# A change to a kernel

A Trainium2 kernel in Tile for eight cores. Each change is traced through the code before it is run; then its result is given, and at the end why.

## The inputs

From the reference program:

~~~python
kernel_name = 'mk_xattn_ffn_d2_seqx_r8_610894'
~~~

The reference program's inputs, by name, type and shape, before any split over the cores:

~~~text
x: bfloat16 [32, 128, 128]
ctx_1024: bfloat16 [32, 128, 128]
L0_xattn_Wq: bfloat16 [128, 128]
L0_xattn_bq: bfloat16 [128]
L0_xattn_Wk: bfloat16 [128, 128]
L0_xattn_bk: bfloat16 [128]
L0_xattn_Wv: bfloat16 [128, 128]
L0_xattn_bv: bfloat16 [128]
L0_xattn_Wo: bfloat16 [128, 128]
L0_xattn_bo: bfloat16 [128]
L0_ffn_gate_w: bfloat16 [8, 128]
L0_ffn_gate_b: bfloat16 [8]
L0_ffn_up_w: bfloat16 [8, 408, 128]
L0_ffn_up_b: bfloat16 [8, 408]
L0_ffn_gp_w: bfloat16 [8, 408, 128]
L0_ffn_gp_b: bfloat16 [8, 408]
L0_ffn_down_w: bfloat16 [8, 128, 408]
L0_ffn_down_b: bfloat16 [8, 128]
L1_xattn_Wq: bfloat16 [128, 128]
L1_xattn_bq: bfloat16 [128]
L1_xattn_Wk: bfloat16 [128, 128]
L1_xattn_bk: bfloat16 [128]
L1_xattn_Wv: bfloat16 [128, 128]
L1_xattn_bv: bfloat16 [128]
L1_xattn_Wo: bfloat16 [128, 128]
L1_xattn_bo: bfloat16 [128]
L1_ffn_wg: bfloat16 [8, 128]
L1_ffn_w1: bfloat16 [8, 256, 128]
L1_ffn_w3: bfloat16 [8, 256, 128]
L1_ffn_w2: bfloat16 [8, 128, 256]
~~~

## The kernel

This version passes the check below. Lines that stand in the diff are not repeated here, as marked.

~~~python
from contextlib import ExitStack
from concourse import mybir
from concourse.masks import make_identity
AF = mybir.ActivationFunctionType
OP = mybir.AluOpType
AX = mybir.AxisListType
ET = mybir.EngineType
BF = mybir.dt.bfloat16
FH = mybir.dt.float16
F32 = mybir.dt.float32
I32 = mybir.dt.int32
SH = ("core_a", "core_b", "hbm")
GROUPS = [list(range(8))]
EPS = 1e-5
QUAD_MAX = (10.9**2 * 128 / 144, 60.0**2 * 8 / 144)
SCALE = (1.0 / 128**0.5, 8.0**-0.5)
def input_shard_spec():
    s3 = (SH, None, None)
    return {
        "x": s3,
        "ctx_1024": s3,
        "L0_ffn_up_w": s3,
        "L0_ffn_gp_w": s3,
        "L0_ffn_down_w": s3,
        "L0_ffn_up_b": (SH, None),
        "L0_ffn_gp_b": (SH, None),
        "L1_ffn_w1": s3,
        "L1_ffn_w3": s3,
        "L1_ffn_w2": s3,
    }
def kernel(tc, ins, outs):
    nc = tc.nc
    out = outs[0] if hasattr(outs[0], "rearrange") else outs[0][:]
    ins = {k: v[:] if v.__class__.__name__ != "AP" else v for k, v in ins.items()}
    V, S, G, T = nc.vector, nc.scalar, nc.gpsimd, nc.tensor
    with ExitStack() as es:
        sb = es.enter_context(tc.sbuf_pool(name="sb", bufs=1))
        wk = es.enter_context(tc.sbuf_pool(name="wk", bufs=2))
        ps = es.enter_context(tc.psum_pool(name="ps", bufs=1))
        def big(shape=(128, 512), dtype=F32):
            return ps.tile(list(shape), dtype, tag="big", name="big", bufs=4)
        def yt(shape=(128, 512), dtype=F32):
            return ps.tile(list(shape), dtype, tag="y", name="y", bufs=2)
        def misc(shape=(128, 512), dtype=F32):
            return ps.tile(list(shape), dtype, tag="m", name="m", bufs=2)
        def scopy(o, i):
# ... lines 47 to 98 stand in the diff
            ld(nc.sync, brow[:, 4 + i, :], wname(1, "b" + n).unsqueeze(0))
# ... lines 100 to 135 stand in the diff
        GB = sb.tile([128, 8, 768], BF, name="GB")
        oall = sb.tile([128, 2, 8, 256], BF, name="oall")
        cc = es.enter_context(
            tc.collective(
                replica_groups=GROUPS, shared_outs=[GA[:], GB[:], oall[:, 0], oall[:, 1]], sems=4
            )
        )
        def allgather(k, dst, src):
            inc = cc.remote_dma_broadcast_einops(dst, src, remote_sem=cc.sems[k], repeat="R p f -> S p R f")
# ... lines 145 to 272 stand in the diff
                    op0=OP.subtract, op1=OP.mult,
                )
        def weigh(po, o):
            rd = wk.tile([128, 2, 16, 1], F32, name="rd")
            V.reciprocal(out=rd[:], in_=po[:, :, :, 8:9])
            V.tensor_tensor(
                out=o[:].rearrange("p b (h d) -> p (b h) d", d=8),
                in0=po[:, :, :, 0:8].rearrange("p b h d -> p (b h) d"),
# ... lines 281 to 350 stand in the diff
                                KT[l][32 * s : 32 * s + 32, kb : kb + 128],
                            )
                        mx = wk.tile([128, 4, 1], F32, name="smx")
                        V.tensor_reduce(out=mx[:], in_=sc[:], axis=AX.X, op=OP.max)
                        d = wk.tile([128, 4, 128], F32, name="sd")
# ... lines 356 to 398 stand in the diff
            for t in range(2):
                V.max(out=mx[:, t, :], in_=lg[:, t, :])
            mid = wk.tile([128, 2, 1], F32, name="mid")
            V.tensor_tensor(out=mid[:], in0=mx[:, :, 0:1], in1=mx[:, :, 1:2], op=OP.add)
            d = wk.tile([128, 2, 8], F32, name="gd")
# ... lines 404 to 422 stand in the diff
                for c, (hh, w) in enumerate(parts[e]):
                    for t in range(2):
                        mm(y[:, e, t, :], hh[:, t * 128 : t * 128 + 128], w, e == 0 and c == 0 and t == 0, c == n - 1)
            if last is None:
# ... lines 427 to 433 stand in the diff
                    G.tensor_tensor(out=acc[:], in0=acc[:], in1=yw[:, e], op=OP.add)
            else:
                for t in range(2):
# ... lines 437 to 564 stand in the diff
~~~

## The check

Each version is built for the chip and then run in the instruction-level simulator with its race detector on. The run must end, and the outputs must be finite and agree with the reference within bounds. A version can fail by a data race, a semaphore race, a deadlock, NaN or inf, wrong values, a read of memory that it has not written, or a refusal by the build. The simulator fills memory that was never written with NaN and refuses most reads of bytes that still belong to an earlier tile. Tile gives a tile its slot at its first write; tiles of one tag take their slots in the order in which the code first writes them, while other ready work may be reordered; a deadlock over slots is found when the kernel is built.

## Change 1, to the kernel above

~~~diff
--- before.py
+++ after.py
@@ -47,52 +47,60 @@
             S.activation(out=o, in_=i, func=AF.Identity)
         def vcopy(o, i):
             V.tensor_copy(out=o, in_=i)
+        id32 = sb.tile([128, 128], F32, name="id32")
+        make_identity(nc, id32[:])
+        nhalf = sb.tile([128, 2], F32, name="nhalf")
+        G.memset(nhalf[:], -0.5)
+        warm = sb.tile([128, 1], F32, name="warm")
+        V.memset(warm[:], 0.0)
+        one127 = sb.tile([1, 128], BF, name="one127")
+        V.memset(one127[:], 0.0)
+        V.memset(one127[:, 127:128], 1.0)
+        ones = sb.tile([1, 128], BF, name="ones")
+        V.memset(ones[:], 1.0)
+        lft = sb.tile([32, 2, 128], BF, name="lft")
+        V.memset(lft[:], 0.0)
+        erow = sb.tile([1, 2, 416], BF, name="erow")
+        V.memset(erow[:, :, 408:416], 0.0)
         ctx = sb.tile([128, 2, 256], BF, name="ctx")
         x_sb = sb.tile([128, 2, 256], BF, name="x_sb")
         wall = sb.tile([128, 8, 128], BF, name="wall")
         brow = sb.tile([1, 8, 128], BF, name="brow")
-        erow = sb.tile([1, 2, 416], BF, name="erow")
         grow = sb.tile([1, 8], BF, name="grow")
         gnat = sb.tile([8, 2, 128], BF, name="gnat")
         gpn = sb.tile([128, 3, 128], BF, name="gpn")
         upn = sb.tile([128, 3, 128], BF, name="upn")
-        lft = sb.tile([32, 2, 128], BF, name="lft")
         dn = sb.tile([128, 408], BF, name="dn")
         dbr = sb.tile([8, 128], BF, name="dbr")
         w1n = sb.tile([128, 2, 128], BF, name="w1n")
         w3n = sb.tile([128, 2, 128], BF, name="w3n")
         w2n = sb.tile([128, 256], BF, name="w2n")
-        V.memset(lft[:], 0.0)
-        V.memset(erow[:], 0.0)
         def ld(eng, dst, src):
             eng.dma_start(out=dst, in_=src)
         def wname(l, n):
             return ins[f"L{l}_xattn_{n}"]
         def half_view(ap):
             return ap.rearrange("b s d -> (b s d)").rearrange("(h p f) -> p h f", h=2, p=128)
-        id32 = sb.tile([128, 128], F32, name="id32")
-        make_identity(nc, id32[:])
-        nhalf = sb.tile([128, 2], F32, name="nhalf")
-        G.memset(nhalf[:], -0.5)
         ld(nc.scalar, x_sb[:], half_view(ins["x"]))
         ld(nc.sync, ctx[:], half_view(ins["ctx_1024"]))
         ld(nc.scalar, wall[:, 0, :], wname(0, "Wq"))
         ld(nc.sync, wall[:, 1, :], wname(0, "Wk"))
-        for i in range(2):
-            ld(nc.gpsimd, brow[:, i, :], wname(0, "b" + "qk"[i]).unsqueeze(0))
+        ld(nc.gpsimd, brow[:, 0, :], wname(0, "bq").unsqueeze(0))
+        ld(nc.gpsimd, brow[:, 1, :], wname(0, "bk").unsqueeze(0))
+        ld(nc.scalar, wall[:, 2, :], wname(0, "Wv"))
         ld(nc.sync, gpn[:], ins["L0_ffn_gp_w"][0, 0:384, :].rearrange("(c p) d -> p c d", p=128))
         ld(nc.scalar, upn[:], ins["L0_ffn_up_w"][0, 0:384, :].rearrange("(c p) d -> p c d", p=128))
-        ld(nc.gpsimd, erow[:, 0, 0:408], ins["L0_ffn_gp_b"])
-        ld(nc.gpsimd, erow[:, 1, 0:408], ins["L0_ffn_up_b"])
-        ld(nc.sync, wall[:, 2, :], wname(0, "Wv"))
-        ld(nc.gpsimd, brow[:, 2, :], wname(0, "bv").unsqueeze(0))
+        ld(nc.sync, dn[:], ins["L0_ffn_down_w"][0])
         ld(nc.sync, lft[0:24, 0, :], ins["L0_ffn_gp_w"][0, 384:408, :])
         ld(nc.sync, lft[0:24, 1, :], ins["L0_ffn_up_w"][0, 384:408, :])
-        ld(nc.sync, dn[:], ins["L0_ffn_down_w"][0])
+        ld(nc.gpsimd, brow[:, 2, :], wname(0, "bv").unsqueeze(0))
+        ld(nc.sync, erow[:, 0, 0:408], ins["L0_ffn_gp_b"])
+        ld(nc.sync, erow[:, 1, 0:408], ins["L0_ffn_up_b"])
         ld(nc.sync, wall[:, 3, :], wname(0, "Wo"))
-        ld(nc.gpsimd, brow[:, 3, :], wname(0, "bo").unsqueeze(0))
+        ld(nc.sync, brow[:, 3, :], wname(0, "bo").unsqueeze(0))
         ld(nc.sync, gnat[:, 0, :], ins["L0_ffn_gate_w"])
         ld(nc.sync, grow[:], ins["L0_ffn_gate_b"].unsqueeze(0))
+        ld(nc.sync, dbr[:], ins["L0_ffn_down_b"])
         for i, n in enumerate("qkvo"):
             ld(nc.sync, wall[:, 4 + i, :], wname(1, "W" + n))
         for i, n in enumerate("qkvo"):
@@ -100,36 +108,25 @@
         ld(nc.sync, w1n[:], ins["L1_ffn_w1"][0].rearrange("(c p) d -> p c d", p=128))
         ld(nc.sync, w3n[:], ins["L1_ffn_w3"][0].rearrange("(c p) d -> p c d", p=128))
         ld(nc.sync, w2n[:], ins["L1_ffn_w2"][0])
-        ld(nc.sync, dbr[:], ins["L0_ffn_down_b"])
         ld(nc.sync, gnat[:, 1, :], ins["L1_ffn_wg"])
-        warm = sb.tile([128, 1], F32, name="warm")
-        V.memset(warm[:], 0.0)
         S.activation(out=warm[:], in_=warm[:], func=AF.Exp)
-        ident = sb.tile([128, 128], BF, name="ident")
-        V.tensor_copy(out=ident[:], in_=id32[:])
-        idh = sb.tile([128, 128], FH, name="idh")
-        G.tensor_copy(out=idh[:], in_=id32[:])
-        nident = sb.tile([128, 128], BF, name="nident")
-        V.tensor_scalar(out=nident[:], in0=id32[:], scalar1=-1.0, scalar2=None, op0=OP.mult)
-        blk = sb.tile([128, 16], F32, name="blk")
-        V.tensor_reduce(out=blk[:], in_=id32[:].rearrange("p (h d) -> p h d", d=8), axis=AX.X, op=OP.add)
-        strip4 = sb.tile([128, 4], F32, name="strip4")
-        V.tensor_reduce(out=strip4[:], in_=id32[:].rearrange("p (s r) -> p s r", s=4), axis=AX.X, op=OP.add)
         cmask = sb.tile([128, 4, 128], FH, name="cmask")
         V.memset(cmask[:], 0.0)
         for j in range(4):
             V.memset(cmask[:, j, :].rearrange("p (s j d) -> p s j d", s=4, j=4)[:, :, j, :], 1.0)
-        one127 = sb.tile([1, 128], BF, name="one127")
-        V.memset(one127[:], 0.0)
-        V.memset(one127[:, 127:128], 1.0)
-        ones = sb.tile([1, 512], BF, name="ones")
-        V.memset(ones[:], 1.0)
+        ident = sb.tile([128, 128], BF, name="ident")
+        V.tensor_copy(out=ident[:], in_=id32[:])
+        nident = sb.tile([128, 128], BF, name="nident")
+        V.tensor_scalar(out=nident[:], in0=id32[:], scalar1=-1.0, scalar2=None, op0=OP.mult)
+        idh = sb.tile([128, 128], FH, name="idh")
+        V.tensor_copy(out=idh[:], in_=id32[:])
+        blk = sb.tile([128, 16], F32, name="blk")
+        strip4 = sb.tile([128, 4], F32, name="strip4")
         xnA = [[sb.tile([128, 2, 128], FH, name=f"xnA{l}{h}") for h in range(2)] for l in range(2)]
         xnF = [[sb.tile([128, 2, 128], F32, name=f"xnF{l}{h}") for h in range(2)] for l in range(2)]
         for h in range(2):
             G.memset(xnA[0][h][:, :, 127:128], 1.0)
-            G.memset(xnA[1][h][:, :, 127:128], 1.0)
-            G.memset(xnF[0][h][:, :, 127:128], 1.0)
+        VA = [sb.tile([128, 4, 16, 9], FH, name=f"VA{l}") for l in range(2)]
         WA = sb.tile([128, 1344], FH, name="WA")
         WB = sb.tile([128, 768], BF, name="WB")
         GA = sb.tile([128, 8, 1344], FH, name="GA")
@@ -145,128 +142,178 @@
             cc.wait_inc(cc.sems[k], inc, acquire=[dst])
         def mm(o, l, r, start=True, stop=True):
             T.matmul(o, lhsT=l, rhs=r, start=start, stop=stop, skip_group_check=True)
+        def run(gen):
+            for _ in gen:
+                pass
+        bg = []
+        def tick(n=1):
+            for _ in range(n):
+                while bg:
+                    try:
+                        next(bg[0])
+                        break
+                    except StopIteration:
+                        bg.pop(0)
+        def flush(gen):
+            while any(b is gen for b in bg):
+                tick()
         def tr_centred(o, w, k, start):
             mm(o, w, ident[0:k, 0:k], start, False)
             mm(o, w[:, 127:128].broadcast_to([k, 128]), nident[0:k, 0:k], False, False)
         ctxT = sb.tile([128, 512], BF, name="ctxT")
-        pc = misc((128, 1024), BF)
-        for h in range(2):
-            for i in range(2):
-                o = (2 * h + i) * 128
-                T.transpose(pc[:, o : o + 128], ctx[:, h, i * 128 : i * 128 + 128], ident[:])
-        for h in range(2):
-            (scopy if h else vcopy)(
-                ctxT[:, h * 256 : h * 256 + 256].rearrange("p (b i q) -> p i b q", b=2, i=2),
-                pc[:, h * 256 : h * 256 + 256].rearrange("p (i b q) -> p i b q", b=2, i=2),
-            )
-        wT, WqM, KT, VA, unsafe, wo32 = [], [], [], [], [], None
-        def prep_qk(l):
-            wt = sb.tile([128, 3, 128], BF, name=f"wT{l}")
-            p = big((128, 4, 128))
-            mm(p[:, 3, :], one127[:], brow[:, 4 * l, :], True, False)
-            for i in range(2):
-                mm(p[:, i, :], wall[:, 4 * l + i, :], ident[:], False, False)
+        def prep_ctx():
+            pc = misc((128, 1024), BF)
+            for h in range(2):
+                for i in range(2):
+                    o = (2 * h + i) * 128
+                    T.transpose(pc[:, o : o + 128], ctx[:, h, i * 128 : i * 128 + 128], ident[:])
+            for h in range(2):
+                (scopy if h else vcopy)(
+                    ctxT[:, h * 256 : h * 256 + 256].rearrange("p (b i q) -> p i b q", b=2, i=2),
+                    pc[:, h * 256 : h * 256 + 256].rearrange("p (i b q) -> p i b q", b=2, i=2),
+                )
+        wT = [sb.tile([128, 3, 128], BF, name=f"wT{l}") for l in range(2)]
+        WqM = [sb.tile([128, 4, 128], FH, name=f"WqM{l}") for l in range(2)]
+        KT = [sb.tile([128, 512], FH, name=f"KT{l}") for l in range(2)]
+        woT = [sb.tile([128, 128], (F32, FH)[l], name=f"woT{l}") for l in range(2)]
+        fl = [sb.tile([1, 1], I32, name=f"fl{l}") for l in range(2)]
+        gateT = sb.tile([128, 2, 8], F32, name="gateT")
+        def prep_qk(l, alloc):
+            p = alloc((128, 4, 128))
+            for i in (1, 0):
+                mm(p[:, i, :], wall[:, 4 * l + i, :], ident[:], i == 1, False)
             tr_centred(p[:, 3, :], wall[:, 4 * l, :], 128, False)
-            wqm = sb.tile([128, 4, 128], FH, name=f"WqM{l}")
-            scopy(wt[:, 0:2, :], p[:, 0:2, :])
+            mm(p[:, 3, :], one127[:], brow[:, 4 * l, :], False, False)
+            yield
+            scopy(wT[l][:, 0:2, :], p[:, 0:2, :])
             V.tensor_tensor(
-                out=wqm[:], in0=p[:, 3:4, :].broadcast_to([128, 4, 128]), in1=cmask[:], op=OP.mult
-            )
-            pk = big()
-            mm(pk[:], brow[:, 4 * l + 1, :], ones[:], True, False)
-            mm(pk[:], wt[:, 1, :], ctxT[:], False, True)
-            kt = sb.tile([128, 512], FH, name=f"KT{l}")
-            vcopy(kt[:], pk[:])
-            wT.append(wt), WqM.append(wqm), KT.append(kt)
-        def prep_v(l):
+                out=WqM[l][:], in0=p[:, 3:4, :].broadcast_to([128, 4, 128]), in1=cmask[:], op=OP.mult
+            )
+            yield
+            pk = alloc()
+            mm(pk[:], brow[:, 4 * l + 1, :], ones[:, 0:1].broadcast_to([1, 512]), True, False)
+            mm(pk[:], wT[l][:, 1, :], ctxT[:], False, True)
+            yield
+            scopy(KT[l][:], pk[:])
+        def prep_v(l, alloc):
             p = misc((128, 128))
             mm(p[:], wall[:, 4 * l + 2, :], ident[:])
-            scopy(wT[l][:, 2, :], p[:])
-            p = big((128, 4, 128))
-            mm(p[:], ones[:, 0:128], brow[:, 4 * l + 2 : 4 * l + 3, :].broadcast_to([1, 4, 128]), True, False)
+            yield
+            vcopy(wT[l][:, 2, :], p[:])
+            V.memset(VA[l][:, :, :, 8:9], 1.0)
+            yield
+            p = alloc((128, 4, 128))
+            mm(p[:], ones[:], brow[:, 4 * l + 2 : 4 * l + 3, :].broadcast_to([1, 4, 128]), True, False)
             for b in range(4):
                 mm(p[:, b, :], ctxT[:, b * 128 : (b + 1) * 128], wT[l][:, 2, :], False, True)
-            va = sb.tile([128, 4, 16, 9], FH, name=f"VA{l}")
-            V.memset(va[:], 1.0)
-            vcopy(va[:, :, :, 0:8], p[:].rearrange("p b (h d) -> p b h d", d=8))
-            VA.append(va)
+            yield
+            vcopy(VA[l][:, :, :, 0:8], p[:].rearrange("p b (h d) -> p b h d", d=8))
         def prep_o(l):
             p = misc((128, 128))
             mm(p[:], wall[:, 4 * l + 3, :], ident[:])
-            t = sb.tile([128, 128], (F32, FH)[l], name=f"woT{l}")
-            vcopy(t[:], p[:])
-            return t
+            yield
+            vcopy(woT[l][:], p[:])
         def guard(l):
             k32 = wk.tile([128, 512], F32, name="k32")
             G.tensor_copy(out=k32[:], in_=KT[l][:])
             b16 = wk.tile([1, 128], BF, name="b16")
             V.tensor_scalar(out=b16[:], in0=brow[:, 4 * l, :], scalar1=1.0 / 16, scalar2=None, op0=OP.mult)
+            if l == 0:
+                V.tensor_reduce(out=blk[:], in_=id32[:].rearrange("p (h d) -> p h d", d=8), axis=AX.X, op=OP.add)
+            yield
             p = misc((128, 128))
             mm(p[:], brow[:, 4 * l, :], b16[:], True, False)
             mm(p[:], wT[l][:, 0, :], wT[l][:, 0, :], False, True)
+            yield
             g = wk.tile([128, 16, 8], F32, name="gq")
             V.tensor_tensor(
                 out=g[:], in0=p[:].rearrange("p (h d) -> p h d", d=8),
                 in1=blk[:].unsqueeze(2).broadcast_to([128, 16, 8]), op=OP.mult,
             )
-            u = yt()
+            yield
+            u = misc()
             mm(u[:], g[:].rearrange("p h d -> p (h d)"), k32[:])
+            yield
             prod = wk.tile([128, 512], F32, name="prod")
             V.tensor_tensor(out=prod[:], in0=u[:], in1=k32[:], op=OP.mult)
-            r = yt()
+            yield
+            r = misc()
             mm(r[0:16, :], blk[:], prod[:])
+            yield
             qm = wk.tile([16, 1], F32, name="qm")
             V.tensor_reduce(out=qm[:], in_=r[0:16, :], axis=AX.X, op=OP.max)
+            yield
             p = misc((128, 128))
             mm(p[0:1, 0:16], qm[:], id32[0:16, 0:16])
+            yield
             q1 = wk.tile([1, 1], F32, name="q1")
             V.tensor_reduce(out=q1[:], in_=p[0:1, 0:16], axis=AX.X, op=OP.max)
-            fl = sb.tile([1, 1], I32, name=f"fl{l}")
-            V.tensor_scalar(out=fl[:], in0=q1[:], scalar1=QUAD_MAX[l], scalar2=None, op0=OP.is_le)
-            unsafe.append(fl)
+            V.tensor_scalar(out=fl[l][:], in0=q1[:], scalar1=QUAD_MAX[l], scalar2=None, op0=OP.is_le)
         def prep_experts0():
-            for k, nat in ((0, gpn), (1, upn)):
-                p = big()
-                mm(p[:, 0:416], one127[:], erow[:, k, :], True, False)
-                for c in range(3):
-                    tr_centred(p[:, c * 128 : (c + 1) * 128], nat[:, c, :], 128, False)
-                tr_centred(p[:, 384:416], lft[:, k, :], 32, False)
-                (scopy if k else vcopy)(WA[:, 416 * k : 416 * k + 416], p[:, 0:416])
             dl = sb.tile([128, 4, 32], BF, name="dl")
             V.memset(dl[:], 0.0)
+            for k, nat in ((0, gpn), (1, upn)):
+                p = misc()
+                for c in range(3):
+                    tr_centred(p[:, c * 128 : (c + 1) * 128], nat[:, c, :], 128, c == 0)
+                    if c == 1:
+                        yield
+                tr_centred(p[:, 384:416], lft[:, k, :], 32, False)
+                mm(p[:, 0:416], one127[:], erow[:, k, :], False, False)
+                yield
+                vcopy(WA[:, 416 * k : 416 * k + 416], p[:, 0:416])
             vcopy(dl[:, :, 0:24], dn[:, 384:408].unsqueeze(1).broadcast_to([128, 4, 24]))
-            p = big()
+            p = misc()
             for c in range(3):
                 mm(p[:, c * 128 : (c + 1) * 128], dn[:, c * 128 : (c + 1) * 128], ident[:])
             mm(p[:, 384:512], dl[:].rearrange("p a b -> p (a b)"), ident[:])
-            scopy(WA[:, 832:1344], p[:])
+            yield
+            vcopy(WA[:, 832:1344], p[:])
             allgather(0, GA[:], WA[:])
         def prep_experts1():
-            p = big()
+            p = misc()
             for i, w in enumerate((w1n[:, 0, :], w1n[:, 1, :], w3n[:, 0, :], w3n[:, 1, :])):
                 mm(p[:, i * 128 : (i + 1) * 128], w, ident[:])
+            yield
             vcopy(WB[:, 0:512], p[:])
-            p = big()
+            yield
+            p = misc()
             for i in range(2):
                 mm(p[:, i * 128 : (i + 1) * 128], w2n[:, i * 128 : (i + 1) * 128], ident[:])
+            yield
             vcopy(WB[:, 512:768], p[:, 0:256])
             allgather(1, GB[:], WB[:])
-        gateT = sb.tile([128, 2, 8], F32, name="gateT")
         def prep_gates():
             p = misc((128, 16))
-            mm(p[:, 0:8], one127[:], grow[:], True, False)
-            tr_centred(p[:, 0:8], gnat[:, 0, :], 8, False)
+            tr_centred(p[:, 0:8], gnat[:, 0, :], 8, True)
+            mm(p[:, 0:8], one127[:], grow[:], False, False)
             mm(p[:, 8:16], gnat[:, 1, :], ident[0:8, 0:8], False, True)
+            yield
             vcopy(gateT[:].rearrange("p a b -> p (a b)"), p[:])
+            for h in range(2):
+                G.memset(xnA[1][h][:, :, 127:128], 1.0)
+                G.memset(xnF[0][h][:, :, 127:128], 1.0)
+        GL = sb.tile([128, 2, 8, 32], FH, name="GL")
+        DLM = sb.tile([128, 8, 128], FH, name="DLM")
+        def leftovers():
+            V.tensor_reduce(out=strip4[:], in_=id32[:].rearrange("p (s r) -> p s r", s=4), axis=AX.X, op=OP.add)
+            for k in range(2):
+                G.tensor_copy(out=GL[:, k, :, :], in_=GA[:, :, 384 + 416 * k : 416 + 416 * k])
+            for e in range(8):
+                G.tensor_scalar(
+                    out=DLM[:, e, :], in0=GA[:, e, 1216:1344], scalar1=strip4[:, e % 4 : e % 4 + 1], scalar2=1.0,
+                    op0=OP.mult, op1=OP.mult,
+                )
         def layernorm(xin, xn, cols):
-            mv = wk.tile([128, 2, 2], F32, name="ln_mv")
+            mv = wk.tile([128, 2, 2], F32, name="ln_mv", bufs=3)
             for t in range(2):
                 st = wk.tile([128, 6], F32, name="ln_st", bufs=4)
                 V.bn_stats(out=st[:], in_=xin[:, t, :])
                 V.bn_aggr(out=mv[:, t, :], in_=st[:])
-            rstd = wk.tile([128, 2], F32, name="ln_rstd")
+            rstd = wk.tile([128, 2], F32, name="ln_rstd", bufs=3)
             G.tensor_scalar(out=rstd[:], in0=mv[:, :, 1], scalar1=EPS, scalar2=0.0, op0=OP.add, op1=OP.add)
             G.tensor_tensor(out=rstd[:], in0=rstd[:], in1=nhalf[:], op=OP.pow)
+            yield
             for t in range(2):
                 V.tensor_scalar(
                     out=xn[:, t, 0:cols], in0=xin[:, t, 0:cols], scalar1=mv[:, t, 0:1], scalar2=rstd[:, t : t + 1],
@@ -281,70 +328,46 @@
                 in1=rd[:].rearrange("p b h o -> p (b h) o").broadcast_to([128, 32, 8]),
                 op=OP.mult,
             )
-        def queries(l, h, xin):
+        QM = [[sb.tile([128, 4, 2, 128], FH, name=f"QM{l}{h}") for h in range(2)] for l in range(2)]
+        def queries(l, h, xin, alloc):
             xn = xnA[l][h]
-            layernorm(xin, xn, 127)
+            yield from layernorm(xin, xn, 127)
+            yield
             p = misc((128, 1024), FH)
             for t in range(2):
                 T.transpose(p[:, t * 128 : t * 128 + 128], xn[:, t, :], idh[:])
+            yield
             xT = wk.tile([128, 2, 128], FH, name="xT")
             vcopy(
                 xT[:].rearrange("p b (i q) -> p i b q", i=2),
                 p[:, 0:256].rearrange("p (i b q) -> p i b q", i=2, b=2),
             )
             xT = xT[:].rearrange("p b q -> p (b q)")
-            qm = sb.tile([128, 4, 2, 128], FH, name=f"QM{l}{h}")
+            yield
             for jj in range(2):
-                p = big((128, 2, 256))
+                p = alloc((128, 2, 256))
                 for j in range(2):
                     mm(p[:, j, :], WqM[l][:, 2 * jj + j, :], xT)
+                yield
                 (vcopy if jj else scopy)(
-                    qm[:, 2 * jj : 2 * jj + 2, :, :].rearrange("p j b q -> p j (b q)"), p[:]
+                    QM[l][h][:, 2 * jj : 2 * jj + 2, :, :].rearrange("p j b q -> p j (b q)"), p[:]
                 )
-            return qm
-        def attend(l, h, b, qm, po):
-            PT = wk.tile([128, 16, 128], (FH, BF)[l], name=f"PT{l}")
-            kb = (2 * h + b) * 128
-            for s in range(4):
-                sc = big()
-                mm(sc[:], KT[l][32 * s : 32 * s + 32, kb : kb + 128], qm[32 * s : 32 * s + 32, :, b, :])
-                S.activation(
-                    out=PT[:, 4 * s : 4 * s + 4, :].rearrange("p h q -> p (h q)"), in_=sc[:], func=AF.Exp,
-                    scale=SCALE[l],
+        flags = {}
+        def flag(l):
+            if l not in flags:
+                flags[l] = nc.values_load(
+                    fl[l][:], engines=[ET.PE, ET.DVE, ET.Activation], min_val=0, max_val=1,
+                    skip_runtime_bounds_check_because="is_le writes 0 or 1",
                 )
-                for hd in range(4 * s, 4 * s + 4):
-                    mm(po[:, b, hd, :], PT[:, hd, :], VA[l][:, 2 * h + b, hd, :])
-        def attention(l, xin, fill):
-            res = []
-            for h in range(2):
-                if h == 0:
-                    qm = queries(l, 0, xin[0])
-                    po = yt((128, 2, 16, 9))
-                    fill[0]()
-                    attend(l, 0, 0, qm, po)
-                    fill[1]()
-                    attend(l, 0, 1, qm, po)
-                    qm2 = queries(l, 1, xin[1])
-                    po2 = yt((128, 2, 16, 9))
-                    attend(l, 1, 0, qm2, po2)
-                    fill[2]()
-                else:
-                    attend(l, 1, 1, qm2, po2)
-                    yield res[0]
-                    qm, po = qm2, po2
-                o = sb.tile([128, 2, 128], (F32, FH)[l], name=f"o{l}{h}")
-                weigh(po, o)
-                attention_slow(l, h, qm, o)
-                res.append(project(l, h, o, xin[h], wo[l]))
-            yield res[1]
-        def attention_slow(l, h, qm, o):
+            return flags[l]
+        def attention_slow(l, h, qm, o, alloc):
             with tc.If(flag(l) < 1):
                 PT = wk.tile([128, 2, 16, 128], BF, name="PS")
                 po = yt((128, 2, 16, 9))
                 for b in range(2):
                     kb = (2 * h + b) * 128
                     for s in range(4):
-                        sc = big((128, 4, 128))
+                        sc = alloc((128, 4, 128))
                         for j in range(4):
                             mm(
                                 sc[:, j, :], qm[32 * s : 32 * s + 32, j, b, :],
@@ -356,43 +379,84 @@
                         V.tensor_tensor(out=d[:], in0=sc[:], in1=mx[:].broadcast_to([128, 4, 128]), op=OP.subtract)
                         e = wk.tile([128, 4, 128], BF, name="se")
                         S.activation(out=e[:], in_=d[:], func=AF.Exp, scale=SCALE[l])
-                        pt = misc((128, 1024), BF)
+                        pt = alloc((128, 1024), BF)
                         for j in range(4):
                             T.transpose(pt[:, j * 128 : j * 128 + 128], e[:, j, :], ident[:])
                         vcopy(PT[:, b, 4 * s : 4 * s + 4, :].rearrange("p h q -> p (h q)"), pt[:, 0:512])
                     for hd in range(16):
                         mm(po[:, b, hd, :], PT[:, b, hd, :], VA[l][:, 2 * h + b, hd, :])
                 weigh(po, o)
-        def project(l, h, o, xin, wo):
+        def attention(l, hooks):
+            o = [sb.tile([128, 2, 128], (F32, FH)[l], name=f"o{l}{h}") for h in range(2)]
+            po, pts, todo = [None, None], {}, []
+            tiles = [(h, b, s) for h in range(2) for b in range(2) for s in range(4)]
+            def values(h, b, s):
+                for j, hd in enumerate(range(4 * s, 4 * s + 4)):
+                    mm(po[h][:, b, hd, :], pts[h, b][:, hd, :], VA[l][:, 2 * h + b, hd, :])
+                if (b, s) == (1, 3):
+                    weigh(po[h], o[h])
+            for i, (h, b, s) in enumerate(tiles):
+                if (b, s) == (0, 0):
+                    po[h] = yt((128, 2, 16, 9))
+                if s == 0:
+                    pts[h, b] = wk.tile([128, 16, 128], (FH, BF)[l], name=f"PT{l}")
+                kb = (2 * h + b) * 128
+                sc = big()
+                mm(sc[:], KT[l][32 * s : 32 * s + 32, kb : kb + 128], QM[l][h][32 * s : 32 * s + 32, :, b, :])
+                S.activation(
+                    out=pts[h, b][:, 4 * s : 4 * s + 4, :].rearrange("p h q -> p (h q)"), in_=sc[:], func=AF.Exp,
+                    scale=SCALE[l],
+                )
+                if i:
+                    values(*tiles[i - 1])
+                if i == 9:
+                    flush(bg[-1] if bg else None)
+                    attention_slow(l, 0, QM[l][0], o[0], misc)
+                if i in hooks:
+                    hooks[i](o)
+                tick(2)
+            values(*tiles[-1])
+            attention_slow(l, 1, QM[l][1], o[1], big)
+            return o
+        xa = {}
+        x16 = [[sb.tile([128, 256], FH, name=f"x16{l}{h}") for h in range(2)] for l in range(2)]
+        comb = [[sb.tile([128, 2, 8], F32, name=f"comb{l}{h}") for h in range(2)] for l in range(2)]
+        acc0 = [sb.tile([128, 2, 128], F32, name=f"acc0{h}") for h in range(2)]
+        def chain(l, h, o, xin):
             dt = (F32, FH)[l]
             p = misc((128, 512) if l == 0 else (128, 1024), dt)
             for b in range(2):
                 T.transpose(p[:, b * 128 : b * 128 + 128], o[:, b, :], (id32, idh)[l][:])
+            yield
             oT = wk.tile([128, 2, 128], dt, name=f"oT{l}")
             vcopy(
                 oT[:].rearrange("p i (b q) -> p b i q", b=2),
                 p[:, 0:256].rearrange("p (b i q) -> p b i q", i=2, b=2),
             )
+            yield
             p = misc((128, 2, 128))
-            mm(p[:], ones[:, 0:128], brow[:, 4 * l + 3 : 4 * l + 4, :].broadcast_to([1, 2, 128]), True, False)
+            mm(p[:], ones[:], brow[:, 4 * l + 3 : 4 * l + 4, :].broadcast_to([1, 2, 128]), True, False)
             for t in range(2):
-                mm(p[:, t, :], oT[:, t, :], wo[:], False, True)
+                mm(p[:, t, :], oT[:, t, :], woT[l][:], False, True)
+            yield
             xo = sb.tile([128, 2, 128], F32, name=f"xa{l}{h}")
             V.tensor_tensor(out=xo[:], in0=p[:], in1=xin, op=OP.add)
-            return xo
-        def gate_input(l, h, xin):
+            xa[l, h] = xo
             xn = xnF[l][h]
-            layernorm(xin, xn, 127 if l == 0 else 128)
+            yield from layernorm(xo, xn, 127 if l == 0 else 128)
+            yield
             p = misc()
             for t in range(2):
                 T.transpose(p[:, t * 128 : t * 128 + 128], xn[:, t, :], id32[:])
+            yield
             x32 = wk.tile([128, 256], F32, name="x32")
-            x16 = sb.tile([128, 256], FH, name=f"x16{l}{h}")
+            scopy(x16[l][h][:], p[:, 0:256])
             vcopy(x32[:], p[:, 0:256])
-            scopy(x16[:], p[:, 0:256])
+            yield
             p = misc((128, 2, 8))
             for t in range(2):
                 mm(p[:, t, :], x32[:, t * 128 : t * 128 + 128], gateT[:, l, :])
+            yield
             lg = wk.tile([128, 2, 8], F32, name="lg")
             vcopy(lg[:], p[:])
             mx = wk.tile([128, 2, 8], F32, name="mx")
@@ -404,19 +468,35 @@
             V.scalar_tensor_tensor(
                 out=d[:], in0=mid[:].broadcast_to([128, 2, 8]), scalar=-0.5, in1=lg[:], op0=OP.mult, op1=OP.add
             )
-            S.activation(out=d[:], in_=d[:], func=AF.Tanh)
             m = wk.tile([128, 2, 8], F32, name="gm")
             V.tensor_tensor(out=m[:], in0=lg[:], in1=mx[:, :, 1:2].broadcast_to([128, 2, 8]), op=OP.is_ge)
+            yield
+            S.activation(out=d[:], in_=d[:], func=AF.Tanh)
+            yield
             V.tensor_scalar(out=d[:], in0=d[:], scalar1=0.5, scalar2=0.5, op0=OP.mult, op1=OP.add)
             V.tensor_tensor(out=m[:], in0=m[:], in1=d[:], op=OP.mult)
             r = wk.tile([128, 2, 1], F32, name="gr")
             V.tensor_reduce(out=r[:], in_=m[:], axis=AX.X, op=OP.add)
             V.tensor_scalar(out=r[:], in0=r[:], scalar1=1e-20 if l == 0 else 0.0, scalar2=None, op0=OP.add)
             V.reciprocal(out=r[:], in_=r[:])
-            comb = sb.tile([128, 2, 8], F32, name=f"comb{l}{h}")
-            V.tensor_tensor(out=comb[:], in0=m[:], in1=r[:].broadcast_to([128, 2, 8]), op=OP.mult)
-            return x16, comb
-        def down(parts, comb, g, acc, last):
+            V.tensor_tensor(out=comb[l][h][:], in0=m[:], in1=r[:].broadcast_to([128, 2, 8]), op=OP.mult)
+            if l == 0:
+                cb = wk.tile([128, 2, 8], FH, name="cb")
+                vcopy(cb[:], comb[l][h][:])
+                yield
+                p = misc((128, 1024), FH)
+                for t in range(2):
+                    T.transpose(p[0:8, t * 128 : t * 128 + 128], cb[:, t, :], idh[:])
+                yield
+                cT = wk.tile([8, 256], FH, name="cT")
+                vcopy(cT[:], p[0:8, 0:256])
+                yield
+                p = misc((128, 2, 128))
+                for t in range(2):
+                    mm(p[:, t, :], cT[:, t * 128 : t * 128 + 128], dbr[:])
+                yield
+                V.tensor_tensor(out=acc0[h][:], in0=p[:], in1=xo[:], op=OP.add)
+        def down(parts, cmb, g, acc, last):
             y = yt((128, 2, 2, 128))
             for e in range(2):
                 n = len(parts[e])
@@ -427,7 +507,7 @@
                 yw = wk.tile([128, 2, 2, 128], F32, name="yw")
                 V.tensor_tensor(
                     out=yw[:], in0=y[:],
-                    in1=comb[:, :, 2 * g : 2 * g + 2].rearrange("p t e -> p e t").unsqueeze(3).broadcast_to([128, 2, 2, 128]),
+                    in1=cmb[:, :, 2 * g : 2 * g + 2].rearrange("p t e -> p e t").unsqueeze(3).broadcast_to([128, 2, 2, 128]),
                     op=OP.mult,
                 )
                 for e in range(2):
@@ -437,128 +517,138 @@
                     for e in range(2):
                         V.scalar_tensor_tensor(
                             out=last[:, t, :] if e else acc[:, t, :], in0=y[:, e, t, :],
-                            scalar=comb[:, t, 2 * g + e : 2 * g + e + 1], in1=acc[:, t, :],
+                            scalar=cmb[:, t, 2 * g + e : 2 * g + e + 1], in1=acc[:, t, :],
                             op0=OP.mult, op1=OP.add,
                         )
-        def ffn0(h, xin, x16, comb):
-            cb = wk.tile([128, 2, 8], FH, name="cb")
-            vcopy(cb[:], comb[:])
-            p = misc((128, 1024), FH)
-            for t in range(2):
-                T.transpose(p[0:8, t * 128 : t * 128 + 128], cb[:, t, :], idh[:])
-            cT = wk.tile([8, 256], FH, name="cT")
-            vcopy(cT[:], p[0:8, 0:256])
-            p = misc((128, 2, 128))
-            for t in range(2):
-                mm(p[:, t, :], cT[:, t * 128 : t * 128 + 128], dbr[:])
-            acc = sb.tile([128, 2, 128], F32, name=f"acc0{h}")
-            V.tensor_tensor(out=acc[:], in0=p[:], in1=xin[:], op=OP.add)
-            count = [0]
-            def pair(ws):
+        def ffn0(done):
+            hs, silus, downs = {}, [], []
+            n = 0
+            def pair(h, key, ws):
+                nonlocal n
                 u, g = big((128, 2, 256)), big((128, 2, 256))
                 for c in range(2):
-                    mm(u[:, c, :], ws[c][1], x16[:])
+                    mm(u[:, c, :], ws[c][1], x16[0][h][:])
                 for c in range(2):
-                    mm(g[:, c, :], ws[c][0], x16[:])
+                    mm(g[:, c, :], ws[c][0], x16[0][h][:])
                 us = wk.tile([128, 2, 256], F32, name="us", bufs=3)
-                count[0] += 1
-                (vcopy if count[0] % 5 == 0 else scopy)(us[:], u[:])
+                n += 1
+                (vcopy if n % 5 == 0 else scopy)(us[:], u[:])
                 z = wk.tile([128, 2, 256], F32, name="z", bufs=3)
                 V.tensor_tensor(out=z[:], in0=g[:], in1=us[:], op=OP.mult)
-                hh = wk.tile([128, 2, 256], FH, name="h", bufs=9)
+                hh = wk.tile([128, 2, 256], FH, name="h", bufs=10)
+                hs[h, key] = hh
+                silus.append((hh, z))
+                if len(silus) > 1:
+                    drain()
+            def drain():
+                hh, z = silus.pop(0)
                 S.activation(out=hh[:], in_=z[:], func=AF.Silu)
-                return [hh[:, 0, :], hh[:, 1, :]]
-            hl = None
-            for g in range(4):
-                ws = [
-                    (GA[:, 2 * g + e, c * 128 : (c + 1) * 128], GA[:, 2 * g + e, 416 + c * 128 : 544 + c * 128])
-                    for e in range(2)
-                    for c in range(3)
-                ]
-                hs = pair(ws[0:2]) + pair(ws[2:4]) + pair(ws[4:6])
-                if hl is None:
-                    hl = pair(
-                        [[GL[:, k, 4 * j : 4 * j + 4, :].rearrange("p e f -> p (e f)") for k in range(2)] for j in range(2)]
-                    )
-                parts = [
-                    [(hs[3 * e + c], GA[:, 2 * g + e, 832 + c * 128 : 960 + c * 128]) for c in range(3)]
-                    + [(hl[g // 2], DLM[:, 2 * g + e, :])]
-                    for e in range(2)
-                ]
+            def group_down(h, g):
+                parts = []
+                for e in range(2):
+                    part = []
+                    for c in range(3):
+                        q = 3 * e + c
+                        part.append((hs[h, (g, q // 2)][:, q % 2, :], GA[:, 2 * g + e, 832 + c * 128 : 960 + c * 128]))
+                    part.append((hs[h, "l"][:, g // 2, :], DLM[:, 2 * g + e, :]))
+                    parts.append(part)
                 x2 = sb.tile([128, 2, 128], F32, name=f"x2{h}") if g == 3 else None
-                down(parts, comb, g, acc, x2)
-            return x2
-        def ffn1(h, xin, x16, comb):
-            acc = xin
-            ob = sb.tile([128, 2, 128], BF, name=f"ob{h}")
-            for g in range(4):
-                parts = []
-                for e in (2 * g, 2 * g + 1):
-                    a, b = big((128, 2, 256)), big((128, 2, 256))
-                    for c in range(2):
-                        mm(a[:, c, :], GB[:, e, c * 128 : (c + 1) * 128], x16[:])
-                    for c in range(2):
-                        mm(b[:, c, :], GB[:, e, 256 + c * 128 : 384 + c * 128], x16[:])
-                    us = wk.tile([128, 2, 256], FH, name="us1", bufs=3)
-                    S.activation(out=us[:], in_=a[:], func=AF.Silu)
-                    hh = wk.tile([128, 2, 256], FH, name="h", bufs=9)
-                    V.tensor_tensor(out=hh[:], in0=b[:], in1=us[:], op=OP.mult)
-                    parts.append(
-                        [(hh[:, c, :], GB[:, e, 512 + c * 128 : 640 + c * 128]) for c in range(2)]
-                    )
-                down(parts, comb, g, acc, ob if g == 3 else None)
+                down(parts, comb[0][h], g, acc0[h], x2)
+                if x2 is not None:
+                    done(h, x2)
+            lw = [
+                [GL[:, k, 4 * j : 4 * j + 4, :].rearrange("p e f -> p (e f)") for k in range(2)] for j in range(2)
+            ]
+            for h in range(2):
+                if h:
+                    flush(bg[0] if bg else None)
+                for g in range(4):
+                    ws = [
+                        (GA[:, 2 * g + e, c * 128 : (c + 1) * 128], GA[:, 2 * g + e, 416 + c * 128 : 544 + c * 128])
+                        for e in range(2)
+                        for c in range(3)
+                    ]
+                    items = [((g, i), ws[2 * i : 2 * i + 2]) for i in range(3)]
+                    if g == 0:
+                        items.append(("l", lw))
+                    for k, (key, w) in enumerate(items):
+                        pair(h, key, w)
+                        if k == 1 and downs:
+                            group_down(*downs.pop(0))
+                        tick()
+                    downs.append((h, g))
+            drain()
+            group_down(*downs.pop(0))
+        def ffn1(done):
+            downs = []
+            for h in range(2):
+                if h:
+                    flush(bg[0] if bg else None)
+                ob = sb.tile([128, 2, 128], BF, name=f"ob{h}")
+                for g in range(4):
+                    parts = []
+                    for e in (2 * g, 2 * g + 1):
+                        a, b = big((128, 2, 256)), big((128, 2, 256))
+                        for c in range(2):
+                            mm(a[:, c, :], GB[:, e, c * 128 : (c + 1) * 128], x16[1][h][:])
+                        for c in range(2):
+                            mm(b[:, c, :], GB[:, e, 256 + c * 128 : 384 + c * 128], x16[1][h][:])
+                        us = wk.tile([128, 2, 256], FH, name="us1", bufs=3)
+                        S.activation(out=us[:], in_=a[:], func=AF.Silu)
+                        hh = wk.tile([128, 2, 256], FH, name="h", bufs=10)
+                        V.tensor_tensor(out=hh[:], in0=b[:], in1=us[:], op=OP.mult)
+                        parts.append(
+                            [(hh[:, c, :], GB[:, e, 512 + c * 128 : 640 + c * 128]) for c in range(2)]
+                        )
+                        if downs and e % 2 == 1:
+                            downs.pop(0)()
+                        tick(2)
+                    def work(h=h, g=g, parts=parts, ob=ob):
+                        down(parts, comb[1][h], g, xa[1, h], ob if g == 3 else None)
+                        if g == 3:
+                            done(h, ob)
+                    downs.append(work)
+            downs.pop(0)()
+        def store(h, ob):
             allgather(2 + h, oall[:, h], ob[:].rearrange("p t d -> p (t d)"))
             nc.sync.dma_start(
                 out=out.rearrange("b s d -> (b s d)").rearrange("(r h p f) -> h p r f", h=2, r=8, p=128)[h],
                 in_=oall[:, h],
             )
         xv = [x_sb[:, h, :].rearrange("p (t d) -> p t d", t=2) for h in range(2)]
-        flags = {}
-        def flag(l):
-            if l not in flags:
-                flags[l] = nc.values_load(
-                    unsafe[l][:], engines=[ET.PE, ET.DVE, ET.Activation], min_val=0, max_val=1,
-                    skip_runtime_bounds_check_because="is_le writes 0 or 1",
-                )
-            return flags[l]
-        wo, GL, DLM = [], None, None
-        def fill_a():
-            prep_experts0()
-            prep_v(0)
-        def fill_b():
-            guard(0)
-        def fill_c():
-            wo.append(prep_o(0))
-            prep_gates()
-        def leftovers():
-            GL = sb.tile([128, 2, 8, 32], FH, name="GL")
-            for k in range(2):
-                G.tensor_copy(out=GL[:, k, :, :], in_=GA[:, :, 384 + 416 * k : 416 + 416 * k])
-            DLM = sb.tile([128, 8, 128], FH, name="DLM")
-            for e in range(8):
-                G.tensor_scalar(
-                    out=DLM[:, e, :], in0=GA[:, e, 1216:1344], scalar1=strip4[:, e % 4 : e % 4 + 1], scalar2=1.0,
-                    op0=OP.mult, op1=OP.mult,
-                )
-            return GL, DLM
-        def none():
-            pass
-        prep_qk(0)
-        att = attention(0, xv, (fill_a, fill_b, fill_c))
-        x1 = next(att)
-        gi = gate_input(0, 0, x1)
-        GL, DLM = leftovers()
-        x1b = next(att)
-        prep_qk(1)
-        prep_v(1)
-        wo.append(prep_o(1))
-        guard(1)
-        prep_experts1()
-        x2 = [ffn0(0, x1, *gi)]
-        x2.append(ffn0(1, x1b, *gate_input(0, 1, x1b)))
-        att = attention(1, [x2[0][:], x2[1][:]], (none, none, none))
-        x3 = next(att)
-        gi = gate_input(1, 0, x3)
-        x3b = next(att)
-        ffn1(0, x3, *gi)
-        ffn1(1, x3b, *gate_input(1, 1, x3b))
+        with tc.manual_schedule():
+            q0 = queries(0, 0, xv[0], big)
+            next(q0)
+            q1 = queries(0, 1, xv[1], misc)
+            next(q1)
+            prep_ctx()
+            run(prep_qk(0, big))
+            run(q0)
+            run(prep_v(0, big))
+            bg += [prep_experts0(), q1, guard(0), prep_o(0), prep_gates()]
+            def after_first(l, xin):
+                def hook(o):
+                    bg.append(chain(l, 0, o[0], xin[0]))
+                return hook
+            def before_second(gen):
+                return lambda o: flush(gen)
+            o = attention(0, {7: before_second(q1), 9: after_first(0, xv)})
+            if bg:
+                flush(bg[-1])
+            leftovers()
+            bg += [chain(0, 1, o[1], xv[1])]
+            first = bg[0]
+            bg += [prep_qk(1, misc), prep_v(1, misc), prep_o(1), guard(1), prep_experts1()]
+            x2 = {}
+            qs = {}
+            def x2_done(h, t):
+                x2[h] = t[:]
+                qs[h] = queries(1, h, t[:], misc)
+                bg.append(qs[h])
+            ffn0(x2_done)
+            flush(qs[0])
+            o = attention(1, {7: before_second(qs[1]), 9: after_first(1, x2)})
+            if bg:
+                flush(bg[-1])
+            bg.append(chain(1, 1, o[1], x2[1]))
+            ffn1(store)
~~~

### Trace

1. Hunks in order.
 - Constants: `id32`, `nhalf`, `one127`, `lft`, `erow` move up. `ones` shrinks to [1,128], and `erow` is zeroed only in columns 408:416.
 - Loads: reordered, with some moved between queues.
 - Setup: `idh` moves to VectorE, `blk` and `strip4` are declared but filled later, and `VA` is declared up front.
 - Prep functions become generators driven by `bg`, `tick` and `flush`. Several bias matmuls move to the end of their groups, and `yt` in `guard` becomes `misc`.
 - `layernorm` and `queries` yield, `QM` is declared up front, and `ln_mv`/`ln_rstd` get 3 slots.
 - `attention` is one 16-tile loop with values one tile late. `attention_slow` takes its PSUM allocator as an argument.
 - `project`, `gate_input` and the start of `ffn0` merge into `chain`.
 - `ffn0`/`ffn1` delay the down projections, and tag "h" goes to 10 slots.
 - The driver runs under `tc.manual_schedule()`.

2. Are all operand bytes written? `erow`: `ld(nc.sync, erow[:, 0, 0:408], ...)` and its twin fill 0:408, and the memset fills 408:416, so all 416 columns read by `mm(p[:, 0:416], one127[:], erow[:, k, :], False, False)` exist. `lft` is zeroed over 32 partitions before DMAs land on 0:24. `VA`: column 8 gets `V.memset(VA[l][:, :, :, 8:9], 1.0)` and 0:8 the copy. `blk` is filled in `guard(0)` before its first reader, the `gq` multiply, and `guard(1)` comes later. `strip4` is filled in the first line of `leftovers`, before DLM reads it.

3. Column 127 of `xnA[1]` and `xnF[0]` is now set in `prep_gates`. `chain(0,0)` reads `xnF[0][0]` after being appended by the hook at i=9; at i=9 `flush(bg[-1] if bg else None)` has already run the list through `prep_gates`. `xnA[0]` keeps its early memset, and `xnF[1]` is written over all 128 columns. Every reader has a writer in front of it.

4. Do the reordered bias matmuls keep the accumulation right? The Trainium skill's PSUM page says a starting matmul clears the bits of the whole bank over its quadrants, and later non-starting writes overwrite where the bit is clear and add where it is set. In `prep_qk`, `p[:, 1, :]` goes first with start True; `p[:, 0, :]` and the first matmul of `tr_centred(p[:, 3, :], ..., False)` then find clear bits and overwrite. The second subtracts, and the bias adds. No later start touches that bank. In `prep_experts0` only c == 0 starts; columns 128:416 are overwritten once, then bias adds over 0:416. In `prep_gates` the start is on columns 0:8, and 8:16 find clear bits. M is 128 in all three, so all quadrants are covered. The sums match the old ones.

5. The shrunken `ones`: `ones[:, 0:1].broadcast_to([1, 512])` streams 512 columns of 1.0 against `brow`, the same product as before. Other uses need [1,128]. Shapes agree.

6. PSUM slots: big 4 + y 2 + misc 2 = 8 banks of 2 KiB. Can a paused generator holding misc starve another? `tick` calls `next(bg[0])` only, so one generator is mid-flight. `q0` and `q1`, advanced by hand, pause after `layernorm`'s rstd step, holding no PSUM but two `ln_mv`/`ln_rstd` pairs out of 3. Each generator finishes reading one misc tile before writing the next. `attention_slow(l, 0, ..., misc)` needs `sc` and `pt`, and the flush before it empties `bg`. The h=1 call uses `big`, while a paused `chain(l,0)` may hold a misc tile; at that point every big tile has been read by its Exp. No cycle arises there.

7. Tag y: `po[0]` is first written at i=1, and `values(*tiles[7])` at i=8 runs `weigh`. `po[1]` is first written at i=9 by `values(*tiles[8])`. Then `attention_slow` writes a third y tile, which takes the slot `po[0]` left. At the end `po[1]` is weighed by `values(*tiles[-1])` before the second slow branch. The PT tag: the third tile is written at i=8, and `pts[0,0]` was last read at i=4. Two slots suffice.

8. Tag "h" in `ffn0`. Writes go 0,1,2 (g0), 3 ("l"), 4-6, 7-9, 10-12, then 13 (h=1, g0). Tile 13 is written by `drain` during pair 14, before `group_down(0, 3)` reads tile 3. Would strict rotation over 10 slots hang? Tile 13 would need tile 3's slot. But slots come from a free pool, and the passing code shows it: with 9 slots its tile 12 was written before `hl` (tile 3) had its last read. At tile 13 the live tiles are 3, 10, 11, 12 and 13, five of ten. The suspicion fails.

9. Is each silu written before its down? Group g's last pair leaves `silus` when the next group's k=0 pair makes the length 2; `group_down` runs at k == 1. Eight appends, seven pops in the loop; `drain()` and one last `group_down` finish. `ffn1` likewise: eight `work`, seven pops, one after. `work` binds its loop values as defaults.

10. Do producers precede consumers by program order? `QM[0][1]` is needed at i=8 and hook 7 flushes `q1`. `fl[0]`: `guard(0)` ends by the i=9 flush, before `flag(0)`. `GA`: `prep_experts0` with its allgather is flushed before `leftovers`. `chain(0,1)` has 14 yields and h=0 gives 4+3+3+3 = 13 ticks, so it is still `bg[0]` at `flush(bg[0] if bg else None)`, which completes `x16[0][1]`, `comb`, `acc0[1]`. `flush(qs[0])` runs everything in front, including `guard(1)` and `prep_experts1`. `qs[1]` is flushed at i=7 of layer 1. `chain(1,1)` has 10 yields against 16 ticks in `ffn1`'s h=0, so `bg` is empty and `flush(None)` returns at once. `xa[1, h]` is looked up inside `work`, after its chain.

11. Engine rules: GpSimd touches only SBUF (`KT`, `GA`, `acc`, `mv`). VectorE multiplies take one PSUM input each: `g` with `us`, `b` with `us`, `po` with `rd`. `bg +=` is in the scope that defines `bg`; `nonlocal n` has its binding in `ffn0`. SBUF growth is about 1 KiB for "h" plus a few bytes.

12. Collectives: the four allgathers use `cc.sems[0..3]` once each, in the same order on every core, each send in front of its own wait. The rest of the collective's setup is unchanged. The meaning of `tc.manual_schedule()` is not printed; taken as keeping written order, every wait looks backwards.

13. Weighing: no definite fault is found. The riskiest new access is tile 13 of tag "h" written while the older "l" tile is live; `name="h", bufs=10` with five live tiles closes it. The remaining risk lies in interleaved generators under a fixed order. The forecast is that the version passes.

Verdict before the run: it passes the check (chance of passing: 82 in 100).

### Result

The version passed the check.

## Why change 1 passed

A near version deadlocked:

~~~text
concourse.bass_interp.DeadlockException: Deadlock detected!
Tile m_459 (needed by I-445, BassTileConditionalBlock from kernel.py::364) is waiting for a slot of tag 'm' (without tag= or offset=, a tile's tag is its name) of pool 'ps' (bufs=2); only 1 of that tag's slots is held (by m_431), but this control-flow block can't start until as many are free as its body uses.
If the tiles on a line above must be live at the same time, raise bufs= for their tag or give some of them another tag.
Core 0, ins I-620, InstTensorReduce from kernel.py::250 deadlocked waiting for instruction I-445, BassTileConditionalBlock from kernel.py::364 to start in instruction I-620
[cut]
~~~

From that version to this one:

~~~diff
--- before.py
+++ after.py
@@ -361,5 +361,5 @@
                 )
             return flags[l]
-        def attention_slow(l, h, qm, o):
+        def attention_slow(l, h, qm, o, alloc):
             with tc.If(flag(l) < 1):
                 PT = wk.tile([128, 2, 16, 128], BF, name="PS")
@@ -368,5 +368,5 @@
                     kb = (2 * h + b) * 128
                     for s in range(4):
-                        sc = big((128, 4, 128))
+                        sc = alloc((128, 4, 128))
                         for j in range(4):
                             mm(
@@ -380,5 +380,5 @@
                         e = wk.tile([128, 4, 128], BF, name="se")
                         S.activation(out=e[:], in_=d[:], func=AF.Exp, scale=SCALE[l])
-                        pt = misc((128, 1024), BF)
+                        pt = alloc((128, 1024), BF)
                         for j in range(4):
                             T.transpose(pt[:, j * 128 : j * 128 + 128], e[:, j, :], ident[:])
@@ -411,10 +411,11 @@
                     values(*tiles[i - 1])
                 if i == 9:
-                    attention_slow(l, 0, QM[l][0], o[0])
+                    flush(bg[-1] if bg else None)
+                    attention_slow(l, 0, QM[l][0], o[0], misc)
                 if i in hooks:
                     hooks[i](o)
                 tick(2)
             values(*tiles[-1])
-            attention_slow(l, 1, QM[l][1], o[1])
+            attention_slow(l, 1, QM[l][1], o[1], big)
             return o
         xa = {}
@@ -632,5 +633,5 @@
             def before_second(gen):
                 return lambda o: flush(gen)
-            o = attention(0, {7: before_second(q1), 9: lambda o: (flush(bg[-1] if bg else None), after_first(0, xv)(o))})
+            o = attention(0, {7: before_second(q1), 9: after_first(0, xv)})
             if bg:
                 flush(bg[-1])
~~~

The rule comes from the near version's message: a control-flow block "can't start until as many are free as its body uses" of a tag's slots. Under a fixed order, a paused generator that holds one `misc` slot therefore blocks any `tc.If` whose body uses both.

Layer 0 ticks at i=0 to 8 make 18 steps: 5 in `prep_experts0`, 5 in `q1` and 8 in `guard(0)`. At i=9 `guard(0)` thus stands just after `mm(p[0:1, 0:16], qm[:], id32[0:16, 0:16])`, holding one `m` slot. Its reader, `V.tensor_reduce(out=q1[:], ...)`, is line 250 of kernel.py by the diff's hunk headers, which is where the message puts I-620. The near version called `attention_slow` there and flushed only in the later hook, so I-445 waited for m_431's slot while I-620 waited for I-445.

Here `flush(bg[-1] if bg else None)` comes first. It puts the read that frees the held slot in front of the block, so both slots can be free when it starts, and it also writes `fl[0]` before `flag(0)` reads it.

The second call is as close. From i=9 to 15, 14 ticks leave `chain(0, 0)` at its fourteenth yield, holding a `misc` tile until `acc0` is written. `attention_slow(l, 1, QM[l][1], o[1], big)` allocates nothing from `misc`, and every `big` tile already has its Exp in front. The near version's `pt = misc(...)` there would likely have blocked too; not run.

On a chip. No chip run of this version is shown, and a pass in the simulator leaves that open.

The trace in hindsight. The forecast was right. Step 6 decided it: it paired "the flush before it empties `bg`" with `misc`, and `big` with a paused `chain(l,0)`. It did not state that the block needs all its slots free at its start; the near message supplies that rule. The pass settles the slot doubts of steps 7 and 8 and the start-flag order of step 4 in the simulator. Step 12 rested on a guess about `tc.manual_schedule()`, whose definition is not printed.

To carry over. When generators pause between writing and reading a PSUM tile, count which one is mid-flight at each `tc.If`, and check that every tag the body uses has its slots free without work that is issued after the block.
